# A change to a kernel

A Trainium2 kernel in Tile. Each change is traced through the code before it is run; then its result is given, and at the end why.

## The inputs

The reference program's inputs, by name, type and shape:

~~~text
x: float32 [1250, 512]
src: int32 [40000]
dst: int32 [40000]
edge_attr_4: float32 [40000, 4]
edge_attr_8: float32 [40000, 8]
L0_gnn_W_up0: float32 [128, 128]
L0_gnn_W_up1: float32 [128, 128]
L0_gnn_W_mlp1: float32 [8, 64]
L0_gnn_W_mlp2: float32 [64, 64]
L0_gnn_W_mlp3: float32 [64, 64]
L0_gnn_W_mlp4: float32 [64, 512]
L0_gnn_W_out0: float32 [256, 128]
L0_gnn_W_out1: float32 [256, 128]
L0_ffn_ln_g: float32 [512]
L0_ffn_ln_b: float32 [512]
L0_ffn_wg_group: float32 [512, 4]
L0_ffn_wg_inner: float32 [4, 512, 8]
L0_ffn_W1: float32 [4, 8, 512, 256]
L0_ffn_b1: float32 [4, 8, 256]
L0_ffn_W2: float32 [4, 8, 256, 512]
L0_ffn_b2: float32 [4, 8, 512]
L0_ffn_gln_g: float32 [4, 512]
L0_ffn_gln_b: float32 [4, 512]
L1_gnn_W1: float32 [512, 1024]
L1_gnn_att_src1: float32 [4, 256]
L1_gnn_att_dst1: float32 [4, 256]
L1_gnn_b1: float32 [1024]
L1_gnn_W2: float32 [1024, 1024]
L1_gnn_att_src2: float32 [4, 256]
L1_gnn_att_dst2: float32 [4, 256]
L1_gnn_b2: float32 [1024]
L1_gnn_fcW: float32 [1024, 512]
L1_gnn_fcb: float32 [512]
L1_ffn_gate_weight: float32 [512, 16]
L1_ffn_w1: float32 [16, 512, 512]
L1_ffn_b1: float32 [16, 512]
L1_ffn_w2: float32 [16, 512, 512]
L1_ffn_b2: float32 [16, 512]
~~~

## The kernel

This version passes the check below. Parts that the changes do not touch are left out, as marked.

~~~python
from contextlib import ExitStack
import concourse.bass as bass
import concourse.tile as tile
from concourse import mybir
from concourse.masks import make_identity
from concourse._compat import with_exitstack
F32 = mybir.dt.float32
F16 = mybir.dt.float16
BF16 = mybir.dt.bfloat16
I32 = mybir.dt.int32
AF = mybir.ActivationFunctionType
ALU = mybir.AluOpType
AX = mybir.AxisListType
PSUM = bass.MemoryType.PSUM
DVE = mybir.EngineType.DVE
SP = mybir.EngineType.SP
N = 1250
P = 125
NC = 10
D = 512
KD = D // 128
E = 40000
EJ = E // P
WIN = 32
NW = -(-N // WIN)
GE = 256
GT = GE // 128
NG = E // GE + NW
CG = 128 // WIN
NS = -(-NG // CG)
# ... lines 31 to 38 left out
BC = 2
NB = NC // BC
BN = BC * P
# ... lines 42 to 53 left out
    return bass.AP(tensor=ap.tensor, offset=ap.offset, ap=[[0, rows], [1, n]])
def spread(eng, out, in_):
    n = out.shape[0]
    m = n - n % 16
    for rows in (slice(0, m), slice(m, n)):
        eng.dma_start(out[rows], in_[rows])
# ... lines 60 to 63 left out
        self.ident = const.tile([128, 128], F32, name="ident")
# ... lines 65 to 71 left out
    def transpose(self, out, in_):
        rows = in_.shape[0]
        self.nc.tensor.transpose(out, in_, self.ident[:rows, :rows])
    def ln_stats(self, pool, chunks, n, name):
        nc = self.nc
        mv = pool.tile([P, n, 2], F32, name=f"{name}_mv")
# ... lines 78 to 92 left out
    def rsqrt(self, pool, out, v, name):
        nc = self.nc
        n = v.shape[1]
        r = pool.tile([P, n], F32, name=f"{name}_r", bufs=2)
        nc.scalar.activation(r, v, AF.Ln, bias=self.eps[:P])
        nc.scalar.activation(r, r, AF.Exp, scale=-0.5)
        t = pool.tile([P, n], F32, name=f"{name}_t", bufs=2)
        nc.vector.tensor_tensor(t, r, r, op=ALU.mult)
        nc.vector.scalar_tensor_tensor(t, v, LN_EPS, t, op0=ALU.add, op1=ALU.mult)
        nc.vector.tensor_scalar(t, t, -0.5, 1.5, op0=ALU.mult, op1=ALU.add)
        nc.vector.tensor_tensor(out, r, t, op=ALU.mult)
    def ln_apply(self, dst, src, mv, r, i):
        self.nc.vector.tensor_scalar(dst, src, mv[:, i, 0:1], r[:, i:i + 1],
                                     op0=ALU.subtract, op1=ALU.mult)
def sort_edges(k, src, dst, attr4, attr8, sorted_d, first, then):
# ... lines 108 to 115 left out
    with ExitStack() as es:
        sp = es.enter_context(tc.tile_pool(name="sort", bufs=1, reuse_waits="tile"))
        ps = es.enter_context(tc.tile_pool(name="sort_ps", bufs=1, reuse_waits="tile", space=PSUM))
# ... lines 119 to 140 left out
        nc.gpsimd.iota(near, pattern=[[-2 * WIN, NW]], base=1, channel_multiplier=0,
                       allow_small_or_imprecise_dtypes=True)
# ... lines 143 to 170 left out
        pt = ps.tile([128, NW + 1], F32, name="pt")
        nc.tensor.matmul(pt, ones, tot, start=True, stop=True)
# ... lines 173 to 192 left out
        upto = sp.tile([128, NW], F32, name="upto")
        nc.vector.tensor_tensor_scan(upto, ones_c, ng, 0.0, op0=ALU.mult, op1=ALU.add)
# ... lines 195 to 199 left out
        nc.vector.tensor_scalar(q, q, float(NS0), None, op0=ALU.max)
        si = sp.tile([NS, 1], F32, name="si")
        nc.gpsimd.iota(si, pattern=[[0, 1]], base=0, channel_multiplier=1,
                       allow_small_or_imprecise_dtypes=True)
        ji = sp.tile([NS, CG], F32, name="ji")
        nc.gpsimd.iota(ji, pattern=[[1, CG]], base=0, channel_multiplier=0,
                       allow_small_or_imprecise_dtypes=True)
        pi = sp.tile([128, 1], F32, name="pi")
        nc.gpsimd.iota(pi, pattern=[[0, 1]], base=0, channel_multiplier=1,
                       allow_small_or_imprecise_dtypes=True)
# ... lines 210 to 218 left out
        nc.vector.scalar_tensor_tensor(g, none, float(E), g, op0=ALU.mult, op1=ALU.add)
# ... lines 220 to 222 left out
        for of, to in (("g1", "win1"), ("g", "win")):
# ... lines 224 to 235 left out
        nc.vector.tensor_reduce(gone, part, axis=AX.X, op=ALU.add)
# ... lines 237 to 247 left out
        to = cols[:, 3, :]
        nc.vector.tensor_tensor(to, home, tmp, op=ALU.add)
        nc.vector.tensor_tensor(tmp, on, none, op=ALU.max)
        nc.vector.scalar_tensor_tensor(to, tmp, FAR, to, op0=ALU.mult, op1=ALU.add)
# ... lines 252 to 282 left out
        ident = k.ident[:NS, :NS]
        def columns(t):
            return t[:, :, None].to_broadcast([NS, CG, WIN])
        wide = sp.tile([NS, 6, CG, WIN], F32, name="wide")
        for i, t in enumerate((on, to, back[:, 0, :], back[:, 1, :], back[:, 2, :], held)):
            nc.vector.tensor_copy(wide[:, i], columns(t))
        wide = wide.rearrange("s i j n -> s i (j n)")
# ... lines 290 to 326 left out
            before = sp.tile([P, P], F32, name="before")
            nc.vector.tensor_scalar(before, dif, 0.0, None, op0=ALU.is_gt)
            pre = ps.tile([P, NW], F32, name="pre")
# ... lines 330 to 347 left out
def up_projection(k, es, x, w, xup_d):
    tc, nc = k.tc, k.nc
    up = es.enter_context(tc.tile_pool(name="up", bufs=1, reuse_waits="tile"))
    ps = es.enter_context(tc.tile_pool(name="up_ps", bufs=2, reuse_waits="tile", space=PSUM))
    words = SW - D
    at = (NC - 1) * P // 4 * 4 + 4
# ... lines 354 to 361 left out
        row = diag[:, i, at + i - c * P:][:, :4 * words]
# ... lines 363 to 370 left out
        pt = ps.tile([128, 4, 128], F32, name="pt")
# ... lines 372 to 376 left out
        po = ps.tile([P, 4, 128], F32, name="po")
# ... lines 378 to 382 left out
def edge_sums(k, tables, sorted_d, xup_d, Ws, sums_d, zero, side):
# ... lines 384 to 392 left out
    with ExitStack() as es:
        cp = es.enter_context(tc.tile_pool(name="e_const", bufs=1, reuse_waits="tile"))
        ep = es.enter_context(tc.tile_pool(name="edges", bufs=2, reuse_waits="tile"))
        ps_a = es.enter_context(tc.tile_pool(name="e_psa", bufs=1, reuse_waits="tile", space=PSUM))
        ps_w = es.enter_context(tc.tile_pool(name="e_psw", bufs=2, reuse_waits="tile", space=PSUM))
        ps_m = es.enter_context(tc.tile_pool(name="e_psm", bufs=1, reuse_waits="tile", space=PSUM))
# ... lines 399 to 415 left out
        row = cp.tile([128, WIN], F32, name="row")
        nc.gpsimd.iota(row, pattern=[[1, WIN]], base=0, channel_multiplier=0,
                       allow_small_or_imprecise_dtypes=True)
        pa = ps_a.tile([128, 8, 128], F32, name="pa")
        pc = ps_a.tile([128, 3 * 512], F32, name="pc")
        pab = pa.rearrange("p (a b) d -> p a b d", a=2)
        pays, idxs, rows, hots, nets, made, outs = {}, {}, {}, {}, {}, {}, {}
# ... lines 423 to 430 left out
            idxs[s] = ep.tile([128, TT], I32, name="idx", bufs=3)
# ... lines 432 to 501 left out
        def sums(s, t, lo=-1, hi=3):
            oh = hots[s][1]
            ms = [made[s, t, j // 2][:, j % 2] for j in range(CG)]
            first, last = s == t == 0, t == GT - 1
# ... lines 506 to 536 left out
        def store(s):
            st = nc.gpsimd.indirect_dma_start(
# ... lines 539 to 657 left out
def out_projection(k, pool, ps, w, x, sums_d, c):
# ... lines 659 to 662 left out
    at = pool.tile([128, 8, P], F32, name="at", bufs=2)
    for h in range(2):
        pt = ps.tile([128, 4, 128], F32, name="pt", bufs=3)
# ... lines 666 to 668 left out
    po = ps.tile([P, 4, 128], F32, name="po", bufs=1)
# ... lines 670 to 677 left out
def adjacency(k, pool, ps, n, sums_d, nb_d, adjT_d, b):
# ... lines 679 to 689 left out
    for r in range(0, NC, 2):
        pt = ps.tile([128, 4, 128], F32, name="pt", bufs=n)[:P].rearrange("p (j i) n -> p j i n", j=2)
# ... lines 692 to 699 left out
def grouped_moe(k, x, sums_d, nb_d, adjT_d, finish, zs_d, W_out0, W_out1, ln_g, ln_b, wg_group, wg_inner,
                W1, b1, W2, b2, gln_g, gln_b):
    tc, nc = k.tc, k.nc
    G, EX, H = 4, 8, 256
    GX = G * EX
    HC = H // 128
    SL, TS, NT = MOE_SL, MOE_TS, MOE_NT
    HS = SL // 2
# ... lines 708 to 710 left out
    with ExitStack() as es:
        mp = es.enter_context(tc.tile_pool(name="moe", bufs=1, reuse_waits="tile"))
# ... lines 713 to 728 left out
        wp = sw.enter_context(tc.tile_pool(name="moe_w", bufs=6, reuse_waits="tile"))
# ... lines 730 to 736 left out
        with ExitStack() as s1:
            tc.keep_in_program_order(nc.scalar.preload_act_table_set("natural_log_exp_and_others"))
            tp = s1.enter_context(tc.tile_pool(name="moe_t", bufs=1, reuse_waits="tile"))
            ps = s1.enter_context(tc.tile_pool(name="moe_ps1", bufs=2, reuse_waits="tile", space=PSUM))
            w_out = out_weights(k, tp, W_out0, W_out1)
            wg = tp.tile([128, KD, G + GX], F32, name="wg")
# ... lines 743 to 755 left out
            pb = ps.tile([128, GX * HC + 2 * KD], F32, name="pl")
# ... lines 757 to 761 left out
            pb = ps.tile([P, GX], F32, name="pl")
# ... lines 763 to 770 left out
            nc.gpsimd.iota(dif, pattern=[[1, P]], base=0, channel_multiplier=-1,
                           allow_small_or_imprecise_dtypes=True)
            before = tp.tile([P, P], F32, name="before")
# ... lines 774 to 777 left out
            nc.gpsimd.iota(ti, pattern=[[0, 1]], base=0, channel_multiplier=1,
                           allow_small_or_imprecise_dtypes=True)
            ei = tp.tile([P, GX], F32, name="ei")
            nc.gpsimd.iota(ei, pattern=[[SL, GX]], base=0, channel_multiplier=0,
                           allow_small_or_imprecise_dtypes=True)
            lim = tp.tile([P, GX], F32, name="lim")
            nc.gpsimd.iota(lim, pattern=[[SL, GX]], base=SL, channel_multiplier=0,
                           allow_small_or_imprecise_dtypes=True)
            rev = tp.tile([P, EX], F32, name="rev")
            nc.gpsimd.iota(rev, pattern=[[-1, EX]], base=EX, channel_multiplier=0,
                           allow_small_or_imprecise_dtypes=True)
# ... lines 789 to 812 left out
            for blk in range(NB):
                cs = slice(blk * BC, (blk + 1) * BC)
                mv = tp.tile([P, BC, 2], F32, name="mv", bufs=2)
                for i in range(BC):
                    c = blk * BC + i
                    out_projection(k, tp, ps, w_out, x, sums_d, c)
                    st = tp.tile([P, 6], F32, name="st", bufs=4)
# ... lines 820 to 830 left out
                for i in range(BC):
# ... lines 832 to 837 left out
                    nT = tp.tile([128, KD, P], F32, name="nT", bufs=2)
                    nc.scalar.copy(nT, pn[:, :, :P])
                    pl = ps.tile([P, G + GX], F32, name="pl")
# ... lines 841 to 863 left out
                pr = ps.tile([P, BC * GX], F32, name="pl")
# ... lines 865 to 867 left out
                wide = [P, BC, GX]
# ... lines 869 to 877 left out
                for i in range(BC):
                    for j in range(4):
                        st = nc.gpsimd.indirect_dma_start(
# ... lines 881 to 887 left out
                if blk == 1:
                    pre = [load(e) for e in range(6)]
            pc = ps.tile([P, GX], F32, name="pl")
# ... lines 891 to 900 left out
            upto = tp.tile([P, GX], F32, name="upto")
# ... lines 902 to 911 left out
            pt = ps.tile([1, NT], F32, name="pl")
# ... lines 913 to 915 left out
            wide = [P, NC, GX]
# ... lines 917 to 951 left out
        with ExitStack() as s2:
            sp = s2.enter_context(tc.tile_pool(name="moe_s", bufs=3, reuse_waits="tile"))
            ps_z = s2.enter_context(tc.tile_pool(name="moe_psz", bufs=1, reuse_waits="tile", space=PSUM))
            ps_h = s2.enter_context(tc.tile_pool(name="moe_psh", bufs=2, reuse_waits="tile", space=PSUM))
            ps_o = s2.enter_context(tc.tile_pool(name="moe_pso", bufs=3, reuse_waits="tile", space=PSUM))
            ps_j = s2.enter_context(tc.tile_pool(name="moe_psj", bufs=1, reuse_waits="tile", space=PSUM))
            def rows(e):
# ... lines 959 to 969 left out
            def expert(turned, w1, w2, bias, halves, n, between, store):
# ... lines 971 to 981 left out
                for j in range(halves):
                    po = ps_o.tile([128, D], F32, name="po")
# ... lines 984 to 1004 left out
            with tc.If(some > 0):
                for c in range(NC):
                    for j in range(4):
                        st = nc.gpsimd.indirect_dma_start(
                            out=zs_d, out_offset=bass.IndirectOffsetOnAxis(ap=over_slot[:, c, j:j + 1],
                                                                          axis=0),
# ... lines 1011 to 1020 left out
                    b = sp.tile([128, HC], F32, name="b1")
# ... lines 1022 to 1027 left out
        with ExitStack() as s3:
            cp = s3.enter_context(tc.tile_pool(name="moe_c", bufs=2, reuse_waits="tile"))
            ps = s3.enter_context(tc.tile_pool(name="moe_ps3", bufs=1, reuse_waits="tile", space=PSUM))
            g, x1_d = finish()
            xT = g.xT
            ys, mTs, pms, pgs, ms, stats, xns, pts, phs, arows = {}, {}, {}, {}, {}, {}, {}, {}, {}, {}
# ... lines 1034 to 1040 left out
                pts[c] = ps.tile([128, 4, 128], F32, name="pt", bufs=2)
# ... lines 1042 to 1053 left out
            def gain(c):
                pgs[c] = [ps.tile([P, D], F32, name=f"pg{a}") for a in range(2)]
# ... lines 1056 to 1092 left out
            def gained(c):
                pg = pgs.pop(c)
# ... lines 1095 to 1097 left out
            def final(c):
                st = stats[c + 2]
# ... lines 1100 to 1104 left out
            def normed(c):
                st = stats[c + 2]
# ... lines 1107 to 1110 left out
                pts[-1 - c] = ps.tile([128, 4, 128], F32, name="pt", bufs=2)
# ... lines 1112 to 1127 left out
                stats[t] = cp.tile([P, 3, 4], F32, name="st", bufs=3)
# ... lines 1129 to 1170 left out
class Gat:
    def __init__(self, k, stack, xT, W, watts, a_d):
        tc, nc = k.tc, k.nc
        self.k, self.xT, self.watts, self.a_d, self.layer = k, xT, watts, a_d, 0
        pool = stack.enter_context(tc.tile_pool(name="gat", bufs=1, reuse_waits="tile", side="right"))
        self.wp = stack.enter_context(tc.tile_pool(name="gat_w", bufs=8, reuse_waits="tile", side="right"))
# ... lines 1177 to 1181 left out
    def load_w(self, W):
        kin, cols = W.shape[0] // 128, W.shape[1] // 512
        w = [[self.wp.tile([128, 512], F32, name="w") for _ in range(kin)] for _ in range(cols)]
# ... lines 1185 to 1188 left out
    def terms(self, pool, ps, tag, lo, hi):
        nc, layer = self.k.nc, self.layer
        n, kin = (hi - lo) * P, self.watts[layer].shape[1]
        pa = ps.tile([128, 4, 128], F32, name=tag, bufs=2).rearrange("p a b -> p (a b)")
        cs = slice(lo * P, hi * P)
        for i in range(kin):
            nc.tensor.matmul(pa[:8, :n], self.watts[layer][:, i, :], self.xT[:, i, cs], start=i == 0,
                             stop=i == kin - 1)
        row = pool.tile([8, 4 * P], F32, name="arow", bufs=2)
        nc.scalar.copy(row[:, :n], pa[:8, :n])
        nc.sync.dma_start(self.a_d[:, cs], row[:, :n])
        return row
    def columns(self, row, ps, tag, lo, hi):
        pa = ps.tile([128, 4, 128], F32, name=tag, bufs=2)
        for c in range(hi - lo):
            self.k.transpose(pa[:P, c, :8], row[:, c * P:(c + 1) * P])
        self.k.nc.scalar.copy(self.acol[:, lo:hi, :], pa[:P, :hi - lo, :8])
    def product(self, ps, tag, bufs, kin, half, c):
        ph = ps.tile([P, 512], F32, name=tag, bufs=bufs)
        for i in range(kin):
            self.k.nc.tensor.matmul(ph, self.xT[:, i, c * P:(c + 1) * P], self.w[half][i],
                                    start=i == 0, stop=i == kin - 1)
        return ph
# ... lines 1212 to 1221 stand in the diff
        kin = W.shape[0] // 128
        g.layer = layer
        if layer > 0:
# ... lines 1225 to 1240 stand in the diff
                    nbs[c] = np_.tile([P, N], BF16, name="nb")
                    spread(nc.sync, nbs[c], nb_d[c])
                for hd in range(lo, hi):
                    junk = np_.tile([P, N], BF16, name="junk", bufs=1)
                    nc.vector.tensor_tensor_reduce(junk, rows[hd], nbs[c], 1.0, -BIG, ALU.subtract,
                                                   ALU.max, mx[:, c, hd:hd + 1])
            def terms_rows(blk, rr, lo, hi):
                cs = slice(blk * BC, (blk + 1) * BC)
                n = hi - lo
                ad = acol[:, cs, HEADS + lo:HEADS + hi]
                mm = op.tile([P, BC, HEADS], F32, name="mm", bufs=2)[:, :, :n]
                nc.vector.tensor_tensor(mm, mx[:, cs, lo:hi], ad, op=ALU.add)
                nc.vector.scalar_tensor_tensor(mm, mm, 0.2, mm, op0=ALU.mult, op1=ALU.max)
                col = op.tile([P, HEADS, BC, 2], F32, name="col", bufs=2)
                cv = col[:, :n].rearrange("p h c a -> p c h a")
                nc.vector.tensor_tensor(cv[:, :, :, 0], ad, mm, op=ALU.subtract)
                nc.vector.scalar_tensor_tensor(cv[:, :, :, 1], ad, 0.2, mm, op0=ALU.mult,
                                               op1=ALU.subtract)
                n *= 2 * BC
                pt = ps_f.tile([128, 512], F32, name="pf")
                k.transpose(pt[:n, :P], col.rearrange("p h c a -> p (h c a)")[:, :n])
                rc = op.tile([BC * 8, P], F32, name="rc", bufs=2)
                nc.vector.tensor_copy(rc[:n], pt[:n, :P])
                r = r_d[(blk * HEADS + lo) * 2 * BC:(blk * HEADS + hi) * 2 * BC, :]
                nc.sync.dma_start(r, rc[:n])
                spread(nc.sync, rr[:, lo:hi].rearrange("p h c a n -> p (h c a n)"),
                       r.rearrange("r n -> (r n)")[None, :].to_broadcast([P, n * P]))
# ... lines 1268 to 1272 left out
            def logits(adjb, rr, hd):
                pT = []
                for half in range(2):
# ... lines 1276 to 1284 left out
                    pf = p.rearrange("p i c n -> p (i c n)")
# ... lines 1286 to 1289 left out
            def gathered(pT, hd, ps):
                for p in pT:
                    pf = p.rearrange("p i c n -> p (i c n)")
                    nc.scalar.activation(pf, pf, AF.Exp)
                o = op.tile([P, BC, HID], F32, name="o", bufs=2)
                po = [ps.tile([P, HID + 1], F32, name="po") for _ in range(BC)]
                for half, p in enumerate(pT):
                    for q in range(BC):
                        for i in range(HS):
                            c = half * HS + i
                            nc.tensor.matmul(po[q], p[:, i, q, :], h[:, c, hd, :],
                                             start=c == 0, stop=c == NC - 1)
                for q in range(BC):
                    rs = op.tile([P, 1], F32, name="rs")
                    nc.vector.tensor_scalar(rs, po[q][:, HID:], 1e-16, None, op0=ALU.add)
                    nc.vector.reciprocal(rs, rs)
                    nc.vector.tensor_scalar(o[:, q, :], po[q][:, :HID], rs, None, op0=ALU.mult)
                return o
            def turned(o, blk, hd, ps):
                pt = ps.tile([128, 2, BC, 128], F32, name="pt")
                for j in range(2):
                    for q in range(BC):
                        k.transpose(pt[:, j, q, :P], o[:, q, j * 128:(j + 1) * 128])
                for j in range(2):
                    nc.scalar.activation(
                        xT[:, 2 * hd + j, blk * BN:(blk + 1) * BN]
# ... lines 1316 to 1321 stand in the diff
                    spread(nc.sync, xc, x_d[c * P:(c + 1) * P, :])
                    nc.gpsimd.tensor_tensor(xc, xc, b, op=ALU.add)
                    pf = ps_f.tile([128, 512], F32, name="pf")
                    for i in range(KH):
                        nc.tensor.matmul(pf[:P], xT[:, i, c * P:(c + 1) * P], fw[i],
# ... lines 1327 to 1332 stand in the diff
                br = np_.tile([KH, 128], F32, name="br", bufs=1)
                nc.scalar.dma_start(br, bias.rearrange("(k p) -> k p", p=128))
                if layer > 0:
                    for lo in range(0, NC, 4):
                        hi = min(lo + 4, NC)
                        g.columns(g.terms(np_, ps_f, "pf", lo, hi), ps_f, "pf", lo, hi)
                for hd in range(HEADS):
                    spread((nc.scalar, nc.sync)[hd % 2], rows[hd], g.a_d[hd:hd + 1, :].to_broadcast([P, N]))
                nc.vector.tensor_scalar(ascol, acol[:, :, :HEADS], 0.2, None, op0=ALU.mult)
                pb = ps_f.tile([128, 512], F32, name="pf")
# ... lines 1343 to 1349 left out
                for c in range(BC):
                    maxes(c, 1, HEADS)
                terms_rows(0, ready[1], 1, HEADS)
                for half in range(2):
                    for c in range(0 if layer > 0 else 2 if half == 1 else NC, NC):
                        g.product_kept(g.product(ps_b, "ph", 3, kin, half, c), half, c)
            with ExitStack() as s3:
                ps_o = s3.enter_context(tc.tile_pool(name="gat_pso", bufs=4, reuse_waits="tile", space=PSUM))
                ps_t = s3.enter_context(tc.tile_pool(name="gat_pst", bufs=2, reuse_waits="tile", space=PSUM))
                if layer == 1:
# ... lines 1360 to 1365 stand in the diff
                    pT = ahead
                    if hd < BC and blk + 2 < NB and layer == 0:
                        maxes((blk + 2) * BC + hd, 0, HEADS)
                    if hd == 2 and blk + 1 < NB:
                        soon = block(blk + 1)
                        terms_rows(blk + 1, soon[1], 0, HEADS)
                    if hd == HEADS - 1:
                        ready = soon
                    if i + 1 < len(units):
                        ahead = logits(*ready, units[i + 1][1])
                    o = gathered(pT, hd, ps_o)
                    if before:
                        turned(*before, ps_t)
                        if layer == 1 and before[2] == HEADS - 1:
                            last(before[1])
                    before = o, blk, hd
# ... lines 1382 to 1460 stand in the diff
                nc.vector.max_index(at[:, i:i + 8], top[:, i:i + 8], cur)
                if i + 8 < CAP:
# ... lines 1463 to 1490 stand in the diff
            ps_x = s2.enter_context(tc.tile_pool(name="ec_psx", bufs=1, reuse_waits="tile", space=PSUM))
            ps_h = s2.enter_context(tc.tile_pool(name="ec_psh", bufs=1, reuse_waits="tile", space=PSUM))
            ps_o = s2.enter_context(tc.tile_pool(name="ec_pso", bufs=4, reuse_waits="tile", space=PSUM))
            def gather(e):
                g = gp.tile([HCAP, 2, D], F32, name="g")
                for j in range(2):
                    nc.gpsimd.indirect_dma_start(
                        out=g[:, j, :], out_offset=None, in_=n_d,
                        in_offset=bass.IndirectOffsetOnAxis(ap=idx[:, j, e:e + 1], axis=0))
                return g
            def turned(g):
                px = ps_x.tile([128, KD, 256], F32, name="px")
                for d in range(KD):
                    for j in range(2):
                        k.transpose(px[:, d, j * HCAP:(j + 1) * HCAP],
                                    g[:, j, d * 128:(d + 1) * 128])
# ... lines 1507 to 1518 stand in the diff
                hT = ep.tile([128, KH, CAP], F32, name="hT")
                for i in range(KH):
                    for d in range(KD):
                        nc.tensor.matmul(ph[:, i, :CAP], w1[:, d, i * 128:(i + 1) * 128], xg[:, d, :],
                                         start=d == 0, stop=d == KD - 1)
                for i in range(KH):
                    nc.scalar.activation(hT[:, i, :], ph[:, i, :CAP], AF.Gelu_apprx_tanh,
                                         bias=b1T[:, e * KH + i:e * KH + i + 1])
                if e + 1 < EX:
# ... lines 1528 to 1538 stand in the diff
                        in_=ye[:, j, :], in_offset=None, compute_op=ALU.add)
def top2(k, pool, logits, n, e, rev, hot, less):
    nc = k.nc
    shape = [P, n, e]
    left = pool.tile(shape, F32, name="t_left", bufs=2)
    t = pool.tile(shape, F32, name="t_h", bufs=2)
    best = []
    cur = logits
    for i in range(2):
        m = pool.tile([P, n], F32, name=f"t_m{i}", bufs=2)
        nc.vector.tensor_reduce(m, cur, axis=AX.X, op=ALU.max)
        nc.vector.tensor_tensor(t, cur, m[:, :, None].to_broadcast(shape), op=ALU.is_equal)
        nc.vector.tensor_tensor(t, t, rev[:, None, :].to_broadcast(shape), op=ALU.mult)
        r = pool.tile([P, n], F32, name=f"t_r{i}", bufs=2)
        nc.vector.tensor_reduce(r, t, axis=AX.X, op=ALU.max)
        nc.vector.tensor_tensor(hot[i], t, r[:, :, None].to_broadcast(shape), op=ALU.is_equal)
        if i == 0:
            nc.vector.scalar_tensor_tensor(left, hot[0], -BIG, cur, op0=ALU.mult, op1=ALU.add)
            cur = left
        best.append(m)
    nc.vector.tensor_tensor(less, best[1], best[0], op=ALU.subtract)
def att_products(k, pool, watts, layers):
    nc = k.nc
    HEADS, HID = 4, 256
    att, w = {}, {}
    def step(layer, i, j):
        W, att_src, att_dst, _ = layers[layer]
        if i == j == 0:
            att[layer] = pool.tile([128, 2, HEADS, HID], F32, name="att")
# ... lines 1568 to 1572 left out
        for hd in range(HEADS):
            junk = pool.tile([128, HID], F32, name="attj")
            nc.vector.scalar_tensor_tensor(
                junk, w[0][:, hd, :], 1.0, att[layer][:, j, hd, :], op0=ALU.mult, op1=ALU.mult,
                accum_out=watts[layer][:, i, j * HEADS + hd:j * HEADS + hd + 1])
    return [lambda layer=layer, i=i, j=j: step(layer, i, j) for layer in range(len(layers))
            for i in range(layers[layer][0].shape[0] // 128) for j in range(2)]
@with_exitstack
def kernel_body(
    ctx: ExitStack, tc: tile.TileContext,
# ... lines 1583 to 1585 left out
    gW1, att_src1, att_dst1, gb1, gW2, att_src2, att_dst2, gb2, fcW, fcb,
    gate_weight, ew1, eb1, ew2, eb2,
    out,
):
    nc = tc.nc
    const = ctx.enter_context(tc.tile_pool(name="const", bufs=1, reuse_waits="tile"))
    dram = ctx.enter_context(tc.tile_pool(name="dram", bufs=1, space=bass.MemoryType.DRAM))
    k = Ctx(tc, const)
    sorted_d = dram.tile([E + GE, PW], F32, name="sorted_d")
    xup_d = dram.tile([N, SW], F32, name="xup_d")
    sums_d = dram.tile([CARRY + 256, SUMS], F32, name="sums_d")
    nb_d = dram.tile([NC, P, N], BF16, name="nb_d")
    adjT_d = dram.tile([NB, P, NC, BN], F32, name="adjT_d")
    x1_d = dram.tile([N, D], F32, name="x1_d")
# ... lines 1600 to 1605 stand in the diff
    with ExitStack() as turned:
        with tc.tile_pool(name="xres", bufs=1, reuse_waits="tile") as xp:
            x = xp.tile([P, NC, D], F32, name="x")
            w_up = xp.tile([128, 2, 128], F32, name="w_up")
            k.keep = const
            def first():
                for c in range(0, NC, 2):
                    spread((nc.scalar, nc.sync)[c // 2 % 2], x[:, c:c + 2, :],
                           rearr_nodes(x_in)[:, c:c + 2, :])
                nc.sync.dma_start(w_up[:, 0, :], W_up0)
                nc.sync.dma_start(w_up[:, 1, :], W_up1)
            tables = sort_edges(k, src, dst, edge_attr_4, edge_attr_8, sorted_d, first,
                                lambda es: up_projection(k, es, x, w_up, xup_d))
            with tc.tile_pool(name="keep", bufs=1, reuse_waits="tile") as keep:
                zero = keep.tile([128, N], F32, name="zero")
                nc.gpsimd.memset(zero, 0.0)
                steps = att_products(k, keep, watts, layers)
# ... lines 1623 to 1625 left out
                    if 4 <= s < 4 + len(steps):
                        steps[s - 4]()
                edge_sums(k, tables, sorted_d, xup_d, (W_mlp1, W_mlp2, W_mlp3, W_mlp4), sums_d, zero,
                          side)
            def finish():
                xT = turned.enter_context(
                    tc.tile_pool(name="xT", bufs=1, reuse_waits="tile", side="right")).tile(
                    [128, 2 * KD, N], F32, name="xT")
                k.gat = Gat(k, turned, xT, gW1, watts, a_d)
# ... lines 1635 to 1642 stand in the diff
    'L0_gnn_W_mlp4', 'L0_gnn_W_out0', 'L0_gnn_W_out1',
    'L0_ffn_ln_g', 'L0_ffn_ln_b', 'L0_ffn_wg_group', 'L0_ffn_wg_inner', 'L0_ffn_W1', 'L0_ffn_b1',
    'L0_ffn_W2', 'L0_ffn_b2', 'L0_ffn_gln_g', 'L0_ffn_gln_b',
    'L1_gnn_W1', 'L1_gnn_att_src1', 'L1_gnn_att_dst1', 'L1_gnn_b1', 'L1_gnn_W2',
    'L1_gnn_att_src2', 'L1_gnn_att_dst2', 'L1_gnn_b2', 'L1_gnn_fcW', 'L1_gnn_fcb',
    'L1_ffn_gate_weight', 'L1_ffn_w1', 'L1_ffn_b1', 'L1_ffn_w2', 'L1_ffn_b2',
]
def kernel(**inputs):
    import numpy as np
# ... lines 1652 to 1655 left out
    for name in _INS:
        a = np.ascontiguousarray(inputs[name])
        arrays[f"in_{name}"] = a
        args.append(nc.dram_tensor(f"in_{name}", a.shape, mybir.dt.from_np(a.dtype),
                                   kind="ExternalInput").ap())
    args.append(nc.dram_tensor("out_x", (N, D), F32, kind="ExternalOutput").ap())
# ... lines 1662 to 1664 left out
~~~

## The check

Each version is built for the chip and then run in the instruction-level simulator with its race detector on. The run must end, and the outputs must be finite and agree with the reference within bounds. A version can fail by a data race, a semaphore race, a deadlock, NaN or inf, wrong values, a read of memory that it has not written, or a refusal by the build. The simulator fills memory that was never written with NaN and refuses most reads of bytes that still belong to an earlier tile. Tile gives a tile its slot at its first write; tiles of one tag take their slots in the order in which the code first writes them, while other ready work may be reordered; a deadlock over slots is found when the kernel is built.

## Change 1, to the kernel above

~~~diff
--- before.py
+++ after.py
@@ -1212,10 +1212,10 @@
     def product_kept(self, ph, half, c):
         self.k.nc.scalar.copy(self.h[:, c, 2 * half:2 * half + 2, 0:256],
                               ph.rearrange("p (a b) -> p a b", a=2))
-def gat(g, x_d, xo_d, nb_d, adjT_d, r_d, layers, fcW, fcb):
+def gat(g, x_d, xo_d, nb_d, adjT_d, r_d, layers, fcW, fcb, gate_weight, n_d, aff_d):
     k, xT, h, mx, acol = g.k, g.xT, g.h, g.mx, g.acol
     tc, nc = k.tc, k.nc
-    HEADS, HID = 4, 256
+    HEADS, HID, EX = 4, 256, 16
     KH = HEADS * HID // 128
     HS = NC // 2
     for layer, (W, _, _, bias) in enumerate(layers):
@@ -1225,16 +1225,17 @@
             g.w = g.load_w(W)
         with ExitStack() as sl:
             lp = sl.enter_context(tc.tile_pool(name="gat_l", bufs=1, reuse_waits="tile"))
-            rows = [lp.tile([P, N], F32, name=f"row{hd}") for hd in range(HEADS)]
             bT = lp.tile([128, KH], F32, name="bT")
             ascol = lp.tile([P, NC, HEADS], F32, name="ascol")
             if layer == 1:
                 b = lp.tile([P, D], F32, name="fcb")
                 spread(nc.scalar, b, bcast_rows(fcb, P))
-            np_ = sl.enter_context(tc.tile_pool(name="gat_nb", bufs=2, reuse_waits="tile"))
             bp = sl.enter_context(tc.tile_pool(name="gat_b", bufs=2, reuse_waits="tile"))
             ep = sl.enter_context(tc.tile_pool(name="gat_e", bufs=4, reuse_waits="tile"))
             op = sl.enter_context(tc.tile_pool(name="gat_o", bufs=4, reuse_waits="tile"))
+            rs = sl.enter_context(ExitStack())
+            np_ = rs.enter_context(tc.tile_pool(name="gat_nb", bufs=2, reuse_waits="tile"))
+            rows = [np_.tile([P, N], F32, name=f"row{hd}", bufs=1) for hd in range(HEADS)]
             nbs = {}
             def maxes(c, lo, hi):
                 if lo == 0:
@@ -1316,6 +1317,8 @@
                         .rearrange("p (q n) -> p q n", n=P), pt[:, j, :, :P], AF.Relu,
                         bias=bT[:, 2 * hd + j:2 * hd + j + 1])
             def last(blk):
+                mv = hp.tile([P, BC, 2], F32, name="mv")
+                xs = []
                 for q in range(BC):
                     c = blk * BC + q
                     xc = op.tile([P, D], F32, name="xc", bufs=2)
@@ -1327,6 +1330,44 @@
                                          start=i == 0, stop=i == KH - 1)
                     nc.vector.tensor_tensor(xc, pf[:P], xc, op=ALU.add)
                     spread(nc.sync, xo_d[c * P:(c + 1) * P, :], xc)
+                    st = hp.tile([P, 6], F32, name="st")
+                    nc.vector.bn_stats(st, xc)
+                    nc.vector.bn_aggr(mv[:, q, :], st)
+                    xs.append(xc)
+                r = hp.tile([P, BC], F32, name="r")
+                k.rsqrt(hp, r, mv[:, :, 1], "rf")
+                aff = hp.tile([P, BC, EX], F32, name="aff")
+                for q in range(BC):
+                    c = blk * BC + q
+                    n = hp.tile([P, D], F32, name="n")
+                    k.ln_apply(n, xs[q], mv, r, q)
+                    spread(nc.scalar, n_d[c * P:(c + 1) * P, :], n)
+                    pt = ps_f.tile([128, 512], F32, name="pf").rearrange("p (d n) -> p d n", d=KD)
+                    for d in range(KD):
+                        k.transpose(pt[:, d, :P], n[:, d * 128:(d + 1) * 128])
+                    nT = hp.tile([128, KD, P], F32, name="nT")
+                    nc.scalar.copy(nT, pt[:, :, :P])
+                    pl = ps_f.tile([128, 512], F32, name="pf")[:P, :EX]
+                    for d in range(KD):
+                        nc.tensor.matmul(pl, nT[:, d, :], wg[:, d, :], start=d == 0, stop=d == KD - 1)
+                    nc.vector.tensor_copy(aff[:, q, :], pl)
+                m = hp.tile([P, BC], F32, name="m")
+                wide = [P, BC, EX]
+                nc.vector.tensor_reduce(m, aff, axis=AX.X, op=ALU.max)
+                nc.vector.tensor_tensor(aff, aff, m[:, :, None].to_broadcast(wide), op=ALU.subtract)
+                nc.scalar.activation(aff, aff, AF.Exp)
+                nc.vector.tensor_reduce(m, aff, axis=AX.X, op=ALU.add)
+                nc.vector.reciprocal(m, m)
+                nc.vector.tensor_tensor(aff, aff, m[:, :, None].to_broadcast(wide), op=ALU.mult)
+                pa = ps_f.tile([128, 512], F32, name="pf").rearrange("p (q n) -> p q n", q=4)
+                for q in range(BC):
+                    k.transpose(pa[:EX, q, :P], aff[:, q, :])
+                at = hp.tile([EX, BC, P], F32, name="at")
+                nc.scalar.copy(at, pa[:EX, :BC, :P])
+                for q in range(BC):
+                    c = blk * BC + q
+                    o = c % HS * P
+                    nc.sync.dma_start(aff_d[c // HS * EX:(c // HS + 1) * EX, o:o + P], at[:, q, :])
             ps_f = sl.enter_context(tc.tile_pool(name="gat_psf", bufs=2, reuse_waits="tile", space=PSUM))
             with ExitStack() as s1:
                 ps_b = s1.enter_context(tc.tile_pool(name="gat_psb", bufs=3, reuse_waits="tile", space=PSUM))
@@ -1360,6 +1401,11 @@
                     fw = g.load_w(fcW)[0]
                 for c in range(BC, NC if layer == 1 else 2 * BC):
                     maxes(c, 0, HEADS)
+                if layer == 1:
+                    rs.close()
+                    hp = sl.enter_context(tc.tile_pool(name="gat_h", bufs=2, reuse_waits="tile"))
+                    wg = hp.tile([128, KD, EX], F32, name="wg", bufs=1)
+                    nc.scalar.dma_start(wg, gate_weight.rearrange("(k p) e -> p k e", p=128))
                 units = [(blk, hd) for blk in range(NB) for hd in range(HEADS)]
                 before = None
                 for i, (blk, hd) in enumerate(units):
@@ -1382,79 +1428,56 @@
                 turned(*before, ps_t)
                 if layer == 1:
                     last(NB - 1)
-def expert_choice(k, x_d, out, gate_weight, W1, b1, W2, b2):
+def expert_choice(k, n_d, aff_d, out, W1, b1, W2, b2):
     tc, nc = k.tc, k.nc
     EX, H = 16, 512
     CAP = N // EX * 2
     HCAP = CAP // 2
     KH = H // 128
     CAP8 = (CAP + 7) // 8 * 8
+    HN = N // 2
+    ROWS = 32 + EX
     with ExitStack() as es:
         mp = es.enter_context(tc.tile_pool(name="ec", bufs=1, reuse_waits="tile"))
-        wp = es.enter_context(tc.tile_pool(name="ec_w", bufs=4, reuse_waits="tile"))
-        dp = es.enter_context(tc.tile_pool(name="ec_d", bufs=1, space=bass.MemoryType.DRAM))
-        n_d = dp.tile([N, D], F32, name="n_d")
+        wp = es.enter_context(tc.tile_pool(name="ec_w", bufs=7, reuse_waits="tile"))
         def load_expert(e):
             w1 = wp.tile([128, KD, H], F32, name="w1")
             nc.sync.dma_start(w1, W1[e].rearrange("(k p) h -> p k h", p=128))
             w2 = wp.tile([128, KH, D], F32, name="w2")
             nc.sync.dma_start(w2, W2[e].rearrange("(k p) d -> p k d", p=128))
             return w1, w2
-        wg = mp.tile([128, KD, EX], F32, name="wg")
-        nc.scalar.dma_start(wg, gate_weight.rearrange("(k p) e -> p k e", p=128))
+        affT = mp.tile([ROWS, HN], F32, name="affT")
+        nc.vector.memset(affT, 0.0)
+        for h in range(2):
+            nc.sync.dma_start(affT[32 * h:32 * h + EX, :], aff_d[h * EX:(h + 1) * EX, :])
         b1r = mp.tile([EX * KH, 128], F32, name="b1r")
         nc.scalar.dma_start(b1r, b1.rearrange("e (k p) -> (e k) p", p=128))
-        b2r = mp.tile([EX, D], F32, name="b2r")
-        nc.scalar.dma_start(b2r, b2)
+        b2r = mp.tile([ROWS, D], F32, name="b2r")
+        for h in range(2):
+            nc.scalar.dma_start(b2r[32 * h:32 * h + EX, :], b2)
         x = mp.tile([P, NC, D], F32, name="x")
         b1T = mp.tile([128, EX * KH], F32, name="b1T")
-        aff = mp.tile([P, NC, EX], F32, name="aff")
-        affT = mp.tile([EX, N], F32, name="affT")
         gate = mp.tile([HCAP, 2, EX], F32, name="gate")
         idx = mp.tile([HCAP, 2, EX], I32, name="idx")
+        both = mp.tile([HCAP, 2, 2, ROWS], F32, name="both")
+        nc.gpsimd.memset(both, 0.0)
+        iot = mp.tile([ROWS, HN], F32, name="iot")
+        for h in range(2):
+            nc.gpsimd.iota(iot[32 * h:32 * h + EX], pattern=[[1, HN]], base=h * HN, channel_multiplier=0,
+                           allow_small_or_imprecise_dtypes=True)
+        taken = mp.tile([ROWS, HN], F32, name="taken")
         pre = []
         with tc.tile_pool(name="ec_t", bufs=1, reuse_waits="tile") as tp, \
-                tc.tile_pool(name="ec_ps1", bufs=2, reuse_waits="tile", space=PSUM) as ps:
+                tc.tile_pool(name="ec_ps1", bufs=1, reuse_waits="tile", space=PSUM) as ps:
             pb = ps.tile([128, EX * KH], F32, name="pb", bufs=1)
             k.transpose(pb, b1r)
             nc.vector.tensor_copy(b1T, pb)
+            pre += [load_expert(e) for e in range(7)]
             for c in range(NC):
-                spread(nc.sync, x[:, c, :], x_d[c * P:(c + 1) * P, :])
-            pre += [load_expert(0), load_expert(1), load_expert(2)]
-            mv = tp.tile([P, NC, 2], F32, name="mv")
-            for c in range(NC):
-                st = tp.tile([P, 6], F32, name="st", bufs=4)
-                nc.vector.bn_stats(st, x[:, c, :])
-                nc.vector.bn_aggr(mv[:, c, :], st)
-            r = tp.tile([P, NC], F32, name="r")
-            k.rsqrt(tp, r, mv[:, :, 1], "rf")
-            for c in range(NC):
-                n = tp.tile([P, D], F32, name="n", bufs=3)
-                k.ln_apply(n, x[:, c, :], mv, r, c)
-                spread(nc.scalar, n_d[c * P:(c + 1) * P, :], n)
-                pt = ps.tile([128, KD, 128], F32, name="pt")
-                for d in range(KD):
-                    k.transpose(pt[:, d, :P], n[:, d * 128:(d + 1) * 128])
-                nT = tp.tile([128, KD, P], F32, name="nT", bufs=2)
-                nc.scalar.copy(nT, pt[:, :, :P])
-                pl = ps.tile([P, EX], F32, name="pl")
-                for d in range(KD):
-                    nc.tensor.matmul(pl, nT[:, d, :], wg[:, d, :], start=d == 0, stop=d == KD - 1)
-                nc.vector.tensor_copy(aff[:, c, :], pl)
-            m = tp.tile([P, NC], F32, name="m")
-            nc.vector.tensor_reduce(m, aff, axis=AX.X, op=ALU.max)
-            nc.vector.tensor_tensor(aff, aff, m[:, :, None].to_broadcast([P, NC, EX]), op=ALU.subtract)
-            nc.scalar.activation(aff, aff, AF.Exp)
-            nc.vector.tensor_reduce(m, aff, axis=AX.X, op=ALU.add)
-            nc.vector.reciprocal(m, m)
-            nc.vector.tensor_tensor(aff, aff, m[:, :, None].to_broadcast([P, NC, EX]), op=ALU.mult)
-            for c in range(NC):
-                pa = ps.tile([EX, 128], F32, name="pl")
-                k.transpose(pa[:, :P], aff[:, c, :])
-                nc.scalar.copy(affT[:, c * P:(c + 1) * P], pa[:, :P])
-            left = tp.tile([EX, N], F32, name="left")
-            top = tp.tile([EX, CAP8], F32, name="top")
-            at = tp.tile([EX, CAP8], mybir.dt.uint32, name="at")
+                spread(nc.sync, x[:, c, :], out[c * P:(c + 1) * P, :])
+            left = tp.tile([ROWS, HN], F32, name="left")
+            top = tp.tile([ROWS, CAP8], F32, name="top")
+            at = tp.tile([ROWS, CAP8], mybir.dt.uint32, name="at")
             cur = affT
             for i in range(0, CAP, 8):
                 nc.vector.max(top[:, i:i + 8], cur)
@@ -1463,28 +1486,28 @@
                     nc.vector.match_replace(out=left, in_to_replace=top[:, i:i + 8], in_values=cur,
                                             imm_value=-1.0)
                     cur = left
-                else:
-                    last = tp.tile([EX, 8], F32, name="last")
-                    nc.vector.tensor_copy(last, top[:, i:i + 8])
-                    nc.vector.memset(last[:, CAP - i:], -1.0)
-                    nc.vector.match_replace(out=left, in_to_replace=last, in_values=cur,
-                                            imm_value=-1.0)
-            atf = tp.tile([EX, CAP8], F32, name="atf")
-            nc.vector.tensor_copy(atf, at)
-            for j in range(2):
-                pg = ps.tile([HCAP, EX], F32, name="pl")
-                k.transpose(pg, atf[:, j * HCAP:(j + 1) * HCAP])
-                nc.vector.tensor_copy(idx[:, j, :], pg)
-                pg = ps.tile([HCAP, EX], F32, name="pl")
-                k.transpose(pg, top[:, j * HCAP:(j + 1) * HCAP])
-                nc.vector.tensor_copy(gate[:, j, :], pg)
-            taken = tp.tile([EX, N], F32, name="taken")
-            nc.vector.scalar_tensor_tensor(taken, left, 0.0, affT, op0=ALU.is_lt, op1=ALU.mult)
-            for c in range(NC):
-                po = ps.tile([P, D], F32, name="pt")
-                nc.tensor.matmul(po, taken[:, c * P:(c + 1) * P], b2r, start=True, stop=True)
-                nc.vector.tensor_tensor(x[:, c, :], po, x[:, c, :], op=ALU.add)
-                spread(nc.sync, out[c * P:(c + 1) * P, :], x[:, c, :])
+            lists = tp.tile([ROWS, 2, CAP], F32, name="lists")
+            nc.vector.tensor_copy(lists[:EX, 0, :], top[:EX, :CAP])
+            nc.vector.tensor_copy(lists[:EX, 1, :], at[:EX, :CAP])
+            nc.vector.tensor_copy(lists[32:, 0, :], top[32:, CAP - 1::-1])
+            nc.vector.tensor_scalar(lists[32:, 1, :], at[32:, CAP - 1::-1], float(HN), None, op0=ALU.add)
+            pgs = [ps.tile([HCAP, 2, 2, EX], F32, name=f"pg{h}") for h in range(2)]
+            for v in range(2):
+                for h in range(2):
+                    for j in range(2):
+                        q = slice(32 * h, 32 * h + EX)
+                        nc.tensor.transpose(pgs[h][:, v, j, :], lists[q, v, j * HCAP:(j + 1) * HCAP],
+                                            k.ident[q, q])
+            pair = tp.tile([HCAP, 2, 2, 2, EX], F32, name="pair")
+            for h in range(2):
+                nc.vector.tensor_copy(pair[:, :, h], pgs[h])
+            first = tp.tile([HCAP, 2, EX], F32, name="first")
+            nc.vector.tensor_tensor(first, pair[:, 0, 0], pair[:, 0, 1], op=ALU.is_ge)
+            nc.vector.tensor_tensor(pair[:, 1, 0], pair[:, 1, 0], pair[:, 1, 1], op=ALU.subtract)
+            nc.vector.tensor_tensor(pair[:, 1, 0], pair[:, 1, 0], first, op=ALU.mult)
+            nc.vector.tensor_tensor(both[:, 1, :, :EX], pair[:, 1, 0], pair[:, 1, 1], op=ALU.add)
+            nc.vector.tensor_copy(idx, both[:, 1, :, :EX])
+            nc.vector.tensor_tensor(gate, pair[:, 0, 0], pair[:, 0, 1], op=ALU.max)
         with ExitStack() as s2:
             ep = s2.enter_context(tc.tile_pool(name="ec_e", bufs=2, reuse_waits="tile"))
             gp = s2.enter_context(tc.tile_pool(name="ec_g", bufs=3, reuse_waits="tile"))
@@ -1507,12 +1530,38 @@
                 xg = ep.tile([128, KD, CAP], F32, name="xg")
                 nc.vector.tensor_copy(xg, px[:, :, :CAP])
                 return xg
+            def second_biases():
+                nc.vector.tensor_copy(both[:, 0, :, :EX], gate)
+                nc.vector.tensor_copy(both[:, :, :, 32:], both[:, :, :, :EX])
+                rows = ep.tile([ROWS, 2, CAP], F32, name="rows", bufs=1)
+                for v in range(2):
+                    pt = ps_o.tile([128, D], F32, name="po")
+                    for j in range(2):
+                        k.transpose(pt[:ROWS, j * HCAP:(j + 1) * HCAP], both[:, v, j, :])
+                    nc.vector.tensor_copy(rows[:, v, :], pt[:ROWS, :CAP])
+                least = ep.tile([ROWS, 1], F32, name="least", bufs=1)
+                nc.vector.tensor_reduce(least, rows[:, 0, :], axis=AX.X, op=ALU.min)
+                nc.vector.scalar_tensor_tensor(rows[:, 1, :], rows[:, 0, :], least, rows[:, 1, :],
+                                               op0=ALU.is_equal, op1=ALU.mult)
+                upto = ep.tile([ROWS, 1], F32, name="upto", bufs=1)
+                nc.vector.tensor_reduce(upto, rows[:, 1, :], axis=AX.X, op=ALU.max)
+                nc.vector.tensor_scalar(taken, iot, upto, None, op0=ALU.is_le)
+                nc.vector.scalar_tensor_tensor(taken, affT, least, taken, op0=ALU.is_equal, op1=ALU.mult)
+                nc.vector.scalar_tensor_tensor(taken, affT, least, taken, op0=ALU.is_gt, op1=ALU.add)
+                nc.vector.tensor_tensor(taken, taken, affT, op=ALU.mult)
+                for c in range(NC):
+                    q, o = 32 * (c // (NC // 2)), c % (NC // 2) * P
+                    po = ps_o.tile([128, D], F32, name="po")
+                    nc.tensor.matmul(po[:P], taken[q:q + EX, o:o + P], b2r[q:q + EX, :], start=True,
+                                     stop=True)
+                    nc.vector.tensor_tensor(x[:, c, :], po[:P], x[:, c, :], op=ALU.add)
+                    spread(nc.scalar, out[c * P:(c + 1) * P, :], x[:, c, :])
             gs = [gather(0), gather(1)]
             xg = turned(gs.pop(0))
             for e in range(EX):
                 w1, w2 = pre.pop(0)
-                if e + 3 < EX:
-                    pre.append(load_expert(e + 3))
+                if e + 7 < EX:
+                    pre.append(load_expert(e + 7))
                 if e + 2 < EX:
                     gs.append(gather(e + 2))
                 ph = ps_h.tile([128, KH, 256], F32, name="ph")
@@ -1528,11 +1577,13 @@
                     xg = turned(gs.pop(0))
                 ye = gp.tile([HCAP, 2, D], F32, name="ye")
                 for j in range(2):
-                    py = ps_o.tile([P, D], F32, name="po")
+                    py = ps_o.tile([128, D], F32, name="po")
                     for i in range(KH):
                         nc.tensor.matmul(py[:HCAP], hT[:, i, j * HCAP:(j + 1) * HCAP], w2[:, i, :],
                                          start=i == 0, stop=i == KH - 1)
                     nc.scalar.activation(ye[:, j, :], py[:HCAP], AF.Copy, scale=gate[:, j, e:e + 1])
+                if e == 0:
+                    second_biases()
                 for j in range(2):
                     nc.gpsimd.indirect_dma_start(
                         out=out, out_offset=bass.IndirectOffsetOnAxis(ap=idx[:, j, e:e + 1], axis=0),
@@ -1600,6 +1651,8 @@
     a_d = dram.tile([8, N], F32, name="a_d")
     r_d = dram.tile([NC * 8, P], F32, name="r_d")
     zs_d = dram.tile([MOE_ROWS, D], F32, name="zs_d")
+    n_d = dram.tile([N, D], F32, name="n_d")
+    aff_d = dram.tile([32, N // 2], F32, name="aff_d")
     layers = (gW1, att_src1, att_dst1, gb1), (gW2, att_src2, att_dst2, gb2)
     watts = [const.tile([128, W.shape[0] // 128, 8], F32, name=f"watt{i}")
              for i, (W, _, _, _) in enumerate(layers)]
@@ -1635,8 +1688,8 @@
                 return k.gat, x1_d
             grouped_moe(k, x, sums_d, nb_d, adjT_d, finish, zs_d, W_out0, W_out1, ln_g, ln_b, wg_group, wg_inner, fW1, fb1, fW2, fb2,
                         gln_g, gln_b)
-        gat(k.gat, x1_d, out, nb_d, adjT_d, r_d, layers, fcW, fcb)
-    expert_choice(k, out, out, gate_weight, ew1, eb1, ew2, eb2)
+        gat(k.gat, x1_d, out, nb_d, adjT_d, r_d, layers, fcW, fcb, gate_weight, n_d, aff_d)
+    expert_choice(k, n_d, aff_d, out, ew1, eb1, ew2, eb2)
 _INS = [
     'x', 'src', 'dst', 'edge_attr_4', 'edge_attr_8',
     'L0_gnn_W_up0', 'L0_gnn_W_up1', 'L0_gnn_W_mlp1', 'L0_gnn_W_mlp2', 'L0_gnn_W_mlp3',
~~~

### Trace

1. Hunks in order.
- `gat` signature gains `gate_weight, n_d, aff_d`; `EX = 16`.
- `rows` move from `lp` to `np_` (bufs=1 each); `np_` opens last, inside the inner stack `rs`.
- `last` gains `mv`, `xs`, `bn_stats`, `rsqrt`, `n_d` stores, gating matmuls on tag `pf`, a softmax, `aff_d` stores; pool `hp`.
- Layer 1: `rs.close()`, opens `gat_h`, loads `wg`.
- `expert_choice`: `ec_w` bufs 4 to 7; `affT`, `b2r`, `iot`, `taken` on `ROWS = 48` partitions, `HN = 625`; `both`; `x` read from `out`.
- Top-k tail replaced by `lists`, `pg0`/`pg1`, `pair`, merge to `idx`, `gate`.
- `second_biases` added on tag `po`; prefetch depth 7; `py` becomes [128, D].
- DRAM tiles `n_d`, `aff_d` [32, 625].

2. Does `rs.close()` free tiles still in use? In layer 1, `for c in range(BC, NC ...)` runs `maxes` for c = 2..9 before the close. The in-loop call needs `layer == 0`. `br` and `g.terms(np_, ...)` sit in `s1`, earlier. SBUF pools opened after `np_` and before the close: none printed (`ps_f`, `ps_b`, `ps_o`, `ps_t` are PSUM), so the SBUF stack order holds. `block` and `logits` bodies are partly left out. `hp` and `wg` are assigned before `last` first runs, inside the unit loop.

3. Slots in `last`. `xc` has bufs=2 and BC = 2: q=0 takes slot 0, q=1 slot 1, both held until `ln_apply(n, xs[q], ...)`. The next block's `xc` waits on those reads, which depend only on this block's work, so no cycle. `pf` (2 slots): pf q0, pf q1, each freed by `tensor_tensor(xc, pf[:P], xc)`; then pt, pl, pt, pl, pa, each read by the copy that follows it. `terms_rows` frees its `pf` by `tensor_copy(rc[:n], ...)`. PSUM banks: 2 + 4 + 2 = 8, unchanged. The four transposes into `pt[:, d, :P]` do not accumulate; `nT` copies columns `:P` only.

4. `aff_d` coverage. HS = 5. c=0: rows 0:16, columns 0:125. c=4: columns 500:625. c=5: rows 16:32, columns 0:125. c=9: rows 16:32, 500:625. All 32 × 625 elements are written, and column o of half h is node 625h + o, matching `float(HN)` and `base=h * HN`.

5. SBUF in `expert_choice`, per partition. `ec_w`: 2 tags × 7 × 8192 = 114688. `ec`: x 20480, affT, iot, taken 2500 each, b2r 2048, both 768, small tiles about 1000: about 31800. `ec_e`: xg 2 × 2496, hT 2 × 2496, rows 1248: about 11300. `ec_g`: g and ye, 3 × 4096 each = 24576. Sum about 178 KiB plus `const`, against about 208 KiB usable. Weight prefetch: `load_expert(e + 7)` is the eighth tile of its tag and takes the slot of expert e after its matmuls; stores in `second_biases` go on `nc.scalar`, so nothing expert e needs queues behind that load.

6. Top-k. CAP = 1250 // 16 × 2 = 156, HCAP = 78, CAP8 = 160. Trips i = 0, 8, ..., 152; the last skips `match_replace` (160 < 156 false). `top` and `at` are filled on columns 0:160, all 48 rows. Rows 16:32 of `affT` hold the `memset(affT, 0.0)` zeros, so they stay finite. `top[32:, CAP - 1::-1]` reads columns 155..0, a step of −1; source and destination start at partition 32.

7. Merge. List A descending, B reversed: `max(A[i], B[155-i])` gives the top 156 of the union. `is_ge` prefers half 0 on ties, the lower index. `(iA - iB) * first + iB` is exact below 1250. Indices within one expert stay unique, as the scatter needs. The transposes from partitions 0:16 and 32:48 are different row tiles and write `pg0` and `pg1`, separate live tiles and thus separate banks; `k.ident[q, q]` starts on the same partition as `lists[q]`. `lists` rows 16:32 are unwritten and `q` never covers them.

8. `second_biases`, `both`. `nc.gpsimd.memset(both, 0.0)` covers all 48 columns; `:EX` and `32:` are then overwritten. `pt[:ROWS, :CAP]` is written in 0:78 and 78:156. `rows`, `least`, `upto` are therefore written on all 48 partitions.

9. Who writes `iot` before `nc.vector.tensor_scalar(taken, iot, upto, None, op0=ALU.is_le)`? The only writer is `nc.gpsimd.iota(iot[32 * h:32 * h + EX], ...)`: h=0 partitions 0:16, h=1 partitions 32:48. `affT` and `both` get a memset; `iot` gets none. The read takes the whole `[ROWS, HN]` tile, so partitions 16:32, 16 × 2500 bytes, are read unwritten. What do they hold? Pool `ec` opens after the `turned` stack closes, on SBUF that `xres` ([125, 10, 512]) and later the `gat_l`, `gat_b`, `gat_e` tiles occupied over partitions 0:125. Those bytes belonged to earlier tiles, and the simulator refuses such a read. Were they never written, `is_le` on NaN gives 0 or 1 and the matmuls read only `taken[q:q + EX]`, so no output would change; the fault is the read itself.

10. Rest of `second_biases`. `b2r` rows 16:32 are unwritten, but the matmul reads `b2r[q:q + EX, :]` only. c=0: q=0, o=0; c=5: q=32, o=0; c=9: q=32, o=500. Consecutive matmuls take different `po` tiles out of 4 slots. `py` tiles are freed by the activations into `ye` before this call. The plain stores to `out` are traced before expert 0's accumulating scatter, and `x` was loaded from `out` before both, so Tile's access history orders them. The mask, greater than `least` or equal with index ≤ `upto`, matches the selection.

11. Weighing. Pools, slots, banks, space and the merge close in steps 2 to 8 and 10. Step 9 stands on every schedule: `second_biases` runs at e = 0 and reads `iot` partitions 16:32 that no instruction wrote under that name, on reused SBUF. A build refusal over the reversed slice or the pool close is possible but not shown by printed lines. The version should build and then stop at `tensor_scalar(taken, iot, upto, ...)` with a read of another tile's bytes.

Verdict before the run: it reads memory that it has not written, or goes out of bounds (chance of passing: 12 in 100).

### Result

The version read memory that it had not written, or went out of bounds.

~~~text
RuntimeError: Attempt to read data for sbuf tensor iot_20031 (id: 2763) accessed memory that's potentially conflicting with
  - adjb_16947 (line 1271, id: 2351)
  - adjb_19034 (line 1271, id: 2635)
  - adjb_19412 (line 1271, id: 2683)
~~~

## Trying a fix

Step 9 found this fault. The message's own tensor, `iot_20031` (id 2763), is the tile whose partitions 16:32 neither iota writes. The three conflicting entries, ids 2351, 2635 and 2683, are `adjb` tiles from line 1271, earlier owners of those bytes, likely in `gat_b`.

~~~diff
--- before.py
+++ after.py
@@ -1463,4 +1463,5 @@
         nc.gpsimd.memset(both, 0.0)
         iot = mp.tile([ROWS, HN], F32, name="iot")
+        nc.vector.memset(iot, 0.0)
         for h in range(2):
             nc.gpsimd.iota(iot[32 * h:32 * h + EX], pattern=[[1, HN]], base=h * HN, channel_multiplier=0,
~~~

The memset gives all 48 partitions of `iot` an owner before both iotas, which then overwrite 0:16 and 32:48. It runs on VectorE, so Tile puts a semaphore between it and the Pool writes. Space and slots stay the same, and partitions 16:32 feed no matmul. `lists` and `b2r` also have a gap but are read only on written rows. The remaining risk is a fault later in the selection mask or the scatter. Chance of passing: 86 in 100.

The patched version passed the check.

The run confirms that `nc.vector.memset(iot, 0.0)` makes the read of `iot` defined, and that no second fault stood behind it for this check; the patched version was not run on a chip. The patch only quiets the check: partitions 16:32 of `taken` feed no matmul, so the outputs are computed as before. It keeps the whole change and adds one VectorE write ahead of the two iotas. That the `adjb` tiles lie in `gat_b` is a guess at left-out lines.

## Why change 1 failed

The rule is the check's: most reads of bytes that still belong to an earlier tile are refused, whether or not the result is used. Before the change there was no `iot`, and `affT`, `left` and `taken` were `[EX, N]` tiles with no gap rows. By the code, the four instructions that write `taken` work partition by partition, so stale values in rows 16:32 reach no output; only the checker objects (on a chip: not run).

The trace in hindsight. Step 9 decided it, with the right tile, partitions and reading instruction. It guessed the earlier owners from pool names ("`xres`", "`gat_l`, `gat_b`, `gat_e`"); the message names `adjb` tiles, whose allocation is left out. Step 2 rested on the left-out bodies of `block` and `logits`. The doubts of step 11, a build refusal over the reversed slice `CAP - 1::-1` or over `rs.close()`, are settled: the version was built and ran, and the patched version keeps both. The trace named no second fault, and the patched version showed none.

To carry over. When a tile is padded so that two groups sit at partitions 0 and 32, list for every such tile which partitions its writers cover and which its readers take. A whole-tile read on VectorE needs the gap rows written first, even where those rows feed no output.
